# A change to a kernel

A Trainium2 kernel in raw Bass. Each change is traced through the code before it is run; then its result is given, and at the end why.

## The inputs

From the reference program:

~~~python
kernel_name = 'mk_early_fusion_d2_tok_img768_r4_1d703c'
~~~

The reference program's inputs, by name, type and shape:

~~~text
x: float32 [32, 3, 128, 128]
txt: float32 [32, 32, 192]
L0_tok_weight: float32 [192, 3, 16, 16]
L0_tok_move_bias: float32 [3]
L0_attn_Wq: float32 [192, 192]
L0_attn_bq: float32 [192]
L0_attn_Wk: float32 [192, 192]
L0_attn_bk: float32 [192]
L0_attn_Wv: float32 [192, 192]
L0_attn_bv: float32 [192]
L0_attn_Wo: float32 [192, 192]
L0_attn_bo: float32 [192]
L0_ffn_slots: float32 [64, 192]
L0_ffn_scale: float32 [64]
L0_ffn_fc1_weight: float32 [64, 192, 768]
L0_ffn_fc1_bias: float32 [64, 768]
L0_ffn_fc2_weight: float32 [64, 768, 192]
L0_ffn_fc2_bias: float32 [64, 192]
L0_ffn_norm_weight: float32 [192]
L1_attn_Wq: float32 [192, 192]
L1_attn_Wk: float32 [192, 192]
L1_attn_Wv: float32 [192, 192]
L1_ffn_Wr: float32 [192, 8]
L1_ffn_W1: float32 [8, 192, 768]
L1_ffn_b1: float32 [8, 768]
L1_ffn_W2: float32 [8, 768, 192]
L1_ffn_b2: float32 [8, 192]
~~~

## The kernel

This version passes the check below. Parts that the changes do not touch are left out, as marked.

~~~python
from contextlib import ExitStack
import itertools
import numpy as np
import concourse.bass as bass
from concourse import mybir
F32 = mybir.dt.float32
BF16 = mybir.dt.bfloat16
F32R = mybir.dt.float32r
ALU = mybir.AluOpType
ACT = mybir.ActivationFunctionType
AX = mybir.AxisListType
B = 32
T_IMG, T_TXT = 64, 32
T = T_IMG + T_TXT
D = 192
HALF = D // 2
PATCH, CIN = 16, 3
KP = CIN * PATCH * PATCH
KC = KP // 128
NH, DH = 12, 16
HH = NH // 2
# ... lines 22 to 27 stand in the diff
GS = 8
NGR = NS // GS
SC = 4
SH = NS // 2
KQ = D // 64
UNIT = 2 * KQ * F
NU = 6
PER = 4
NE = 8
NW1, NW2K = NE * F, NE * D
NW2 = FC * NW2K
# ... lines 39 to 42 left out
NTOK = B * T
# ... lines 44 to 47 left out
UNROLL = 4
def item(eng, sem, b, per=1):
    eng.wait_ge(sem, b * per + per)
def reused(eng, sem, b, depth, per=1):
    if not isinstance(b, int) or b >= depth:
        eng.wait_ge(sem, b * per - (depth - 1) * per)
def steps(eng, n, stages, unroll=UNROLL, depth=UNROLL):
    last = max(lag for _, lag in stages)
    first = -(-(last + depth) // unroll) * unroll
    for t in range(first):
        for stage, lag in stages:
            if t >= lag:
                stage(t - lag, (t - lag) % unroll)
    end = n // unroll
    with eng.Fori(first // unroll, end) as j:
        for u in range(unroll):
            for stage, lag in stages:
                stage(j * unroll + (u - lag), (u - lag) % unroll)
    for t in range(end * unroll, n + last):
        for stage, lag in stages:
            if t - lag < n:
                stage(t - lag, (t - lag) % unroll)
def few_steps(n, stages, unroll=2):
    for t in range(n + max(lag for _, lag in stages)):
        for stage, lag in stages:
            if 0 <= t - lag < n:
                stage(t - lag, (t - lag) % unroll)
# ... lines 75 to 86 left out
def build(nc, A):
    with ExitStack() as ctx:
        g = Prog(nc)
        def sem(name):
            return ctx.enter_context(nc.semaphore(name))
        def sb(name, shape, dt=F32):
            return ctx.enter_context(nc.sbuf_tensor(name, shape, dt))
        g.ident = sb("ident", [128, 128])
# ... lines 95 to 97 left out
        g.s_const = sem("s_const")
# ... lines 99 to 109 left out
        g.s_e, g.s_hi, g.s_lo, g.s_top, g.s_b1r = (sem(n) for n in ("s_e", "s_hi", "s_lo", "s_top", "s_b1r"))
        g.s_x = [sem(f"s_x{i}") for i in range(NX)]
        g.s_add = sem("s_add")
        g.s_ring = [sem(f"s_ring{i}") for i in range(NU)]
        psum = ctx.enter_context(nc.psum_tensor("psum", [128, 8, 512], F32))
        g.ps = psum
        with ExitStack() as lists:
            def small(name, shape):
                return lists.enter_context(nc.sbuf_tensor(name, shape, F32))
            with ExitStack() as layer0:
                def small0(name, shape):
                    return layer0.enter_context(nc.sbuf_tensor(name, shape, F32))
                g.ring.append(small0("ring_last", [128, UNIT])[:, :])
                g.nw = small0("nw", [T, D])
                g.slT = small0("slT", [HALF, 2, NS])
                with ExitStack() as weights:
# ... lines 126 to 132 stand in the diff
                    attention0(nc, A, g)
                soft_moe(nc, A, g)
            g.clear_sems()
            held.close()
            expert_weights(nc, g, held)
            g.lg = small("t_lg", [T, B, NE])
            g.colsum = small("t_colsum", [T, NE])
            g.iota, g.padrow = small("iota", [128, 128]), small("padrow", [128, 2])
            g.before, g.tokid = small("before", [T, T]), small("tokid", [T, B])
            g.s_rw = g.phase_sem("s_rw")
            attention1(nc, A, g)
# ... lines 144 to 146 left out
def layernorm_scale(eng_v, eng_s, g, s):
    st = g.stats
    mean, half_diff, var, sq = (g.lnt[:, i, :] for i in range(4))
    if eng_v is not None:
        v = eng_v
        v.tensor_tensor(mean, st[:, :, 1], st[:, :, 4], ALU.add).then_inc(s, 1)
        v.tensor_tensor(half_diff, st[:, :, 1], st[:, :, 4], ALU.subtract).then_inc(s, 1)
        v.tensor_tensor(var, st[:, :, 2], st[:, :, 5], ALU.add).then_inc(s, 1)
# ... lines 155 to 160 left out
        v.reciprocal(g.rstd[:, :], sq).then_inc(s, 1)
# ... lines 162 to 186 left out
def load_attention0(sp, A, g):
    w = g.a0
    sp.dma_start(w["sl"][:, :], A["slots"]).then_inc(g.s_slw, 16)
    sp.dma_start(w["sl_scale"][:, :], A["slot_scale"].unsqueeze(1)).then_inc(g.s_slw, 16)
    sp.dma_start(g.nw[:, :], A["norm_w"].unsqueeze(0).broadcast_to([T, D])).then_inc(g.s_slw, 16)
    sp.dma_start(w["wqk"][0:HALF, :, :], A["a0_wqk"][0:D, :].rearrange("(k p) n -> p k n", k=2)).then_inc(g.s_w0, 16)
    sp.dma_start(w["wqk"][HALF:HALF + 1, 1, :], A["a0_wqk"][D:D + 1, :]).then_inc(g.s_w0, 16)
    sp.dma_start(w["wv"][0:HALF, :, :], A["a0_wv"][0:D, :].rearrange("(k p) n -> p k n", k=2)).then_inc(g.s_w0, 16)
    sp.dma_start(w["wv"][HALF:HALF + 1, 1, :], A["a0_wv"][D:D + 1, :]).then_inc(g.s_w0, 16)
    sp.dma_start(w["wo"][:, :, :], A["a0_wo"].rearrange("(r p) n -> p r n", r=NG)).then_inc(g.s_w0, 16)
    sp.dma_start(w["bo"][:, :], A["a0_bo"].unsqueeze(0).broadcast_to([T, D])).then_inc(g.s_w0, 16)
    sp.dma_start(w["hmask"][:, :], A["head_mask"]).then_inc(g.s_w0, 16)
def embed(nc, A, g):
# ... lines 200 to 205 left out
    with ExitStack() as ctx:
        def sem(name):
            return g.phase_sem(name)
        def sb(name, shape, dt=F32):
            return ctx.enter_context(nc.sbuf_tensor(name, shape, dt))
# ... lines 211 to 216 left out
        ones = sb("ones_e", [128, 128])
        sf = sb("sf", [128, D])
        s_w, s_txt = sem("e_w"), sem("e_txt")
        s_x = [sem(f"e_x{c}") for c in range(NCH)]
        s_ones, s_wsign, s_wabs, s_sfps, s_sf = (sem(n) for n in ("e_ones", "e_wsign", "e_wabs", "e_sfps", "e_sf"))
        s_sign, s_row, s_edge, s_tile, s_out, s_stats, s_ln = (
            sem(n) for n in ("e_sign", "e_row", "e_edge", "e_tile", "e_out", "e_stats", "e_ln"))
        block = ctx.enter_context(nc.Block())
        @block.sync
        def _(sp):
            sp.dma_start(w_raw[:, :, :], A["tok_w"].rearrange("(k p) e -> p k e", p=128)).then_inc(s_w, 16)
            sp.dma_start(move[:, :], A["tok_move"]).then_inc(s_w, 16)
            sp.dma_start(keep[:, :], A["tok_keep"]).then_inc(s_w, 16)
# ... lines 230 to 236 left out
            sp.dma_start(g.ident[:, :], A["ident"]).then_inc(g.s_const, 16)
            load_attention0(sp, A, g)
        @block.gpsimd
        def _(pool):
            pool.memset(ones[:, :], 1.0 / KP).then_inc(s_ones, 1)
            pool.wait_ge(s_w, 48)
# ... lines 243 to 251 left out
        def _(act):
            act.wait_ge(s_w, 48)
# ... lines 254 to 261 left out
            layernorm_scale(None, act, g, s_ln)
        @block.tensor
        def _(pe):
            pe.wait_ge(s_ones, 1)
            pe.wait_ge(s_wabs, 1)
            for k in range(KC):
                mm = pe.matmul(g.ps[:, 7, 0:D], ones[:, :], w_raw[:, k, :], start=(k == 0), stop=(k == KC - 1))
# ... lines 269 to 279 left out
        def _(v):
# ... lines 281 to 284 left out
            def scale_tiles(c):
                for u in range(TPC):
                    v.wait_ge(s_tile, c * TPC + u + 1)
                    for i in range(2):
                        b = c * (2 * TPC) + 2 * u + i
                        v.tensor_tensor(g.h[0:T_IMG, bass.ds(b, 1), :],
                                        g.ps[64 * i:64 * i + 64, u, 0:D].unsqueeze(1),
                                        sf[64 * i:64 * i + 64, :].unsqueeze(1), ALU.mult).then_inc(s_out, 1)
# ... lines 293 to 297 left out
                    v.bn_stats(g.stats[:, bass.ds(c * SPC + i, 1), :].rearrange("p a s -> p (a s)"),
                               g.h[:, bass.ds(c * SPC + i, 1), :].rearrange("p a d -> p (a d)")).then_inc(s_stats, 1)
            v.wait_ge(s_stats, B)
            layernorm_scale(v, None, g, s_ln)
def attention0(nc, A, g):
    with ExitStack() as ctx:
        def sem(name):
            return g.phase_sem("a_" + name)
        def sb(name, shape, dt=F32):
            return ctx.enter_context(nc.sbuf_tensor("a_" + name, shape, dt))
        wqk, wv, wo, bo, hmask, sl, sl_scale = (
# ... lines 309 to 335 stand in the diff
        bank_qk = g.ps[0:HALF, 1, 0:4 * T].rearrange("p (m t) -> p m t", t=T)
        bank_oT = g.ps[:, 2, 0:NG * T].rearrange("p (r t) -> p r t", t=T)
# ... lines 338 to 344 stand in the diff
            for u in range(NU):
# ... lines 346 to 376 stand in the diff
            act.activation(sl_junk[:, :], sl[:, :], ACT.Square, accum_out=sl_n[:, 0:1]).then_inc(s_sl, 1)
# ... lines 378 to 383 stand in the diff
                act.activation(xT[0:HALF, i % 2, :, :],
                               bank_x[0:HALF, 0:2 * T].rearrange("p (k t) -> p k t", k=2), ACT.Copy).then_inc(s_xTs, 1)
# ... lines 386 to 393 stand in the diff
                act.activation(vv[:, i, :, 0:DH],
                               bank_x[0:T, 2 * T:2 * T + D].rearrange("p (h d) -> p h d", d=DH), ACT.Copy).then_inc(s_vs, 1)
            def exponent(b, i):
                item(act, s_sub, b)
                act.activation(p[:, i % 2, :, :], p[:, i % 2, :, :], ACT.Exp, scale=DH ** -0.5).then_inc(s_exp, 1)
            def p_copy(b, rounds):
                for r in rounds:
                    act.wait_ge(s_pTp, b * NG + r + 1)
                    reused(act, s_oTp, b, 1)
                    act.activation(pT[:, r, :, :], bank_pT[r].rearrange("p (h t) -> p h t", t=T),
                                   ACT.Copy).then_inc(s_pTs, 1)
            def p_copy_first(b, i):
# ... lines 406 to 417 stand in the diff
            def norm_input(b, i):
                reused(v, s_xTp, b, 2)
                v.tensor_scalar(xn[:, i % 2, :].unsqueeze(1), g.h[:, bass.ds(b, 1), :], g.rstd[:, bass.ds(b, 1)],
                                g.nmr[:, bass.ds(b, 1)], ALU.mult, ALU.add).then_inc(s_xn, 1)
            def residual(b, i):
                item(v, s_op, b)
                item(v, s_bo, b)
                hb = g.h[:, bass.ds(b, 1), :]
                v.tensor_tensor(hb, bank_out.unsqueeze(1), hb, ALU.add).then_inc(s_res, 1)
                v.wait_ge(s_res, b + 1)
                v.bn_stats(g.stats[:, bass.ds(b, 1), :].rearrange("p a s -> p (a s)"),
                           hb.rearrange("p a d -> p (a d)")).then_inc(s_st, 1)
            def maximum(b, i):
                item(v, s_sc, b)
                v.tensor_reduce(mx[:, i % 2, :].rearrange("p (r h) -> p r h", r=NG), scores, AX.X, ALU.max).then_inc(s_mx, 1)
            def subtract(b, i):
                item(v, s_mx, b)
                reused(v, s_pTp, b, 2, NG)
# ... lines 436 to 451 stand in the diff
            v.reciprocal(sl_n[:, 3:4], sl_n[:, 2:3]).then_inc(s_sl, 1)
            v.wait_ge(s_sl, 3)
# ... lines 454 to 460 stand in the diff
        def _(pe):
            pe.wait_ge(g.s_const, 16)
            pe.wait_ge(s_sl, 4)
            for k in range(2):
                mm = pe.transpose(slT_ps[:, k, :], sl[:, k * HALF:(k + 1) * HALF], g.ident[0:NS, 0:NS])
            mm.then_inc(s_slT, 1)
            pe.wait_ge(s_w, 7 * 16)
            pe.wait_ge(s_set, 1)
            pe.wait_ge(s_sl, 5)
            def transpose_x(b, i):
                item(pe, s_xn, b)
                reused(pe, s_vs, b, 1)
                for hf in range(2):
                    mm = pe.transpose(bank_x[0:HALF, hf * T:(hf + 1) * T], xn[:, i % 2, hf * HALF:(hf + 1) * HALF],
                                      g.ident[0:T, 0:T])
                mm.then_inc(s_xTp, 1)
            def project(b, i):
                item(pe, s_xTs, b)
                reused(pe, s_qks, b, 1)
                k = i % 2
                for m in range(4):
                    pe.matmul(bank_qk[:, m, :], wqk[0:HALF, 0, m * HALF:(m + 1) * HALF], xT[0:HALF, k, 0, :],
                              start=True, stop=False)
                    mm = pe.matmul(bank_qk[:, m, :], wqk[:, 1, m * HALF:(m + 1) * HALF], xT[:, k, 1, :],
                                   start=False, stop=True)
                mm.then_inc(s_qkp, 1)
# ... lines 487 to 499 stand in the diff
                    mm = pe.transpose(bank_pT[r][:, j * T:(j + 1) * T], p[:, i % 2, r * HG + j, :], g.ident[0:T, 0:T])
                mm.then_inc(s_pTp, 1)
# ... lines 502 to 515 stand in the diff
                reused(pe, s_res, b, 2)
                reused(pe, s_oTs, b, 1)
# ... lines 518 to 528 stand in the diff
                reused(pe, s_res, b, 1)
                for r in range(NG):
                    mm = pe.matmul(bank_out, oT[:, r, :], wo[:, r, :], start=(r == 0), stop=(r == NG - 1))
                mm.then_inc(s_op, 1)
            steps(pe, B, [(project, 1), (turn_first, 3), (score, 2), (transpose_x, 0), (attend, 3), (output, 4)])
def soft_moe(nc, A, g):
    with ExitStack() as ctx:
        def sb(name, shape, dt=F32):
            return ctx.enter_context(nc.sbuf_tensor("m_" + name, shape, dt))
        g.yT = sb("yT", [128, KQ, SH, B])
        g.combT = sb("combT", [128, B, T])
        dispatch(nc, A, g)
# ... lines 541 to 543 left out
def dispatch(nc, A, g):
# ... lines 545 to 547 left out
    with ExitStack() as ctx:
        def sem(name):
            return g.phase_sem("d_" + name)
        def sb(name, shape, dt=F32):
            return ctx.enter_context(nc.sbuf_tensor("d_" + name, shape, dt))
        u = sb("u", [T, B, D])
        junk = sb("junk", [T, D])
        xT = sb("xT", [HALF, 2, 2, 2, T])
# ... lines 556 to 566 left out
        (s_neg, s_u, s_sq, s_xTp, s_xTs, s_raw, s_ms, s_root, s_chain, s_scales, s_lg, s_lgT, s_cmx, s_csub, s_cexp,
         s_csum, s_crs, s_c, s_dmx, s_dsub, s_dexp, s_dsum, s_drs, s_d, s_dTp, s_cTp, s_dTs, s_cTs, s_yp, s_ys) = (
             sem(n) for n in ("neg", "u", "sq", "xTp", "xTs", "raw", "ms", "root", "chain", "scales", "lg", "lgT",
                              "cmx", "csub", "cexp", "csum", "crs", "c", "dmx", "dsub", "dexp", "dsum", "drs", "d",
                              "dTp", "cTp", "dTs", "cTs", "yp", "ys"))
        b_x = [g.ps[0:HALF, i, 0:4 * T].rearrange("p (b k t) -> p b k t", b=2, k=2) for i in range(2)]
# ... lines 573 to 583 left out
        def _(v):
# ... lines 585 to 589 left out
            with v.Fori(0, B // UNROLL) as j:
                for i in range(UNROLL):
                    b = j * UNROLL + i
                    v.scalar_tensor_tensor(u[:, bass.ds(b, 1), :], g.h[:, bass.ds(b, 1), :], neg_mean[:, bass.ds(b, 1)],
                                           g.nw[:, :].unsqueeze(1), ALU.add, ALU.mult).then_inc(s_u, 1)
            v.wait_ge(s_root, 1)
            v.reciprocal(in_scale[:, :], root[:, 0, :]).then_inc(s_chain, 1)
# ... lines 597 to 604 left out
            v.reciprocal(lg_scale[:, :], ss[:, :]).then_inc(s_chain, 1)
# ... lines 606 to 609 left out
            def logits(q, i):
# ... lines 611 to 614 left out
                v.tensor_reduce(cs[:, i, 0, :], lg[:, chunk(q), :], AX.X, ALU.max).then_inc(s_cmx, 1)
            def dispatch_max(q, i):
                item(v, s_lgT, q)
                v.tensor_reduce(dsm[:, i, 0, :], b_lgT, AX.X, ALU.max).then_inc(s_dmx, 1)
                item(v, s_dmx, q)
                reused(v, s_dTp, q, 2)
                v.tensor_tensor(dm[:, i, :, :], b_lgT, wide(dsm[:, i, 0, :], T), ALU.subtract).then_inc(s_dsub, 1)
            def combine_sum(q, i):
                item(v, s_cexp, q)
                v.tensor_reduce(cs[:, i, 1, :], lg[:, chunk(q), :], AX.X, ALU.add).then_inc(s_csum, 1)
                item(v, s_csum, q)
                reused(v, s_c, q, 2)
                v.reciprocal(cs[:, i, 2, :], cs[:, i, 1, :]).then_inc(s_crs, 1)
            def dispatch_sum(q, i):
                item(v, s_dexp, q)
                v.tensor_reduce(dsm[:, i, 1, :], dm[:, i, :, :], AX.X, ALU.add).then_inc(s_dsum, 1)
                item(v, s_dsum, q)
                reused(v, s_d, q, 2)
                v.reciprocal(dsm[:, i, 2, :], dsm[:, i, 1, :]).then_inc(s_drs, 1)
# ... lines 634 to 639 left out
        def _(pool):
            def combine_sub(q, i):
                item(pool, s_cmx, q)
                item(pool, s_lgT, q)
                pool.tensor_tensor(lg[:, chunk(q), :], lg[:, chunk(q), :], wide(cs[:, i, 0, :], NS),
                                   ALU.subtract).then_inc(s_csub, 1)
# ... lines 646 to 654 left out
        def _(act):
            act.wait_ge(s_ms, 1)
            act.activation(root[:, 0, :], t_ms[:, :], ACT.Sqrt).then_inc(s_root, 1)
            def x_copy(q, i):
                item(act, s_xTp, q)
                reused(act, s_raw, q, 2)
                act.activation(xT[:, i % 2, :, :, :], b_x[i % 2], ACT.Copy).then_inc(s_xTs, 1)
# ... lines 662 to 676 left out
            def turned_copy(q, i):
                item(act, s_cTp, q)
                act.activation(g.combT[:, chunk(q), :], b_cT, ACT.Copy).then_inc(s_cTs, 1)
            def y_copy(q, i):
                item(act, s_yp, q)
                act.activation(g.yT[:, :, :, chunk(q)].rearrange("p k s b -> p b k s"), b_y,
                               ACT.Copy).then_inc(s_ys, 1)
            few_steps(NQ, [(dispatch_exp, 1), (combine_exp, 1), (turned_copy, 2), (y_copy, 3)])
        @block.tensor
        def _(pe):
            def transpose_x(q, i):
# ... lines 688 to 693 left out
                mm.then_inc(s_xTp, 1)
# ... lines 695 to 720 left out
            def gather(q, i):
                item(pe, s_dTs, q)
                reused(pe, s_ys, q, 1)
                for b in range(CH):
                    for k in range(KQ):
                        for r in range(2):
                            mm = pe.matmul(b_y[64 * r:64 * r + 64, b, k, :], u[:, q * CH + b, 64 * k:64 * k + 64],
                                           dT[:, i, b, SH * r:SH * (r + 1)], start=True, stop=True,
                                           tile_position=(0, 64 * r))
# ... lines 730 to 732 left out
def slot_ffn(nc, A, g):
    with ExitStack() as ctx:
        def sem(name):
            return g.phase_sem("f_" + name)
        def sb(name, shape, dt=F32):
            return ctx.enter_context(nc.sbuf_tensor("f_" + name, shape, dt))
# ... lines 739 to 744 left out
        s_b1, s_b2, s_h1, s_hid_a, s_hid_v, s_hTp, s_hb, s_gelu, s_y2p, s_y2s = (
            sem(n) for n in ("b1", "b2", "h1", "hid_a", "hid_v", "hTp", "hb", "gelu", "y2p", "y2s"))
        s_y2 = [sem(f"y2_{i}") for i in range(2)]
# ... lines 748 to 752 left out
        def _(sp):
            sp.dma_start(b1[:, :, :, :], A["slot_b1"].rearrange("p (g k c) -> p g k c", g=NGR, k=NCK)).then_inc(s_b1, 16)
            for u in range(NU, NGR * PER):
# ... lines 756 to 761 left out
                if u == NU:
                    sp.dma_start(g.y2[NS:2 * NS, :, :], A["fc2_b"].unsqueeze(1).broadcast_to([NS, B, D])).then_inc(s_b2, 16)
            sp.wait_ge(s_b2, 16)
        @block.scalar
        def _(act):
            def evacuate(gr):
                for n in range(2):
# ... lines 769 to 771 left out
                    act.activation(hid[:, 0, n * N2:(n + 1) * N2], b_h[n][0], ACT.Copy).then_inc(s_hid_a, 1)
# ... lines 773 to 791 left out
        def _(v):
# ... lines 793 to 798 left out
            def add_bias(gr):
# ... lines 800 to 820 left out
        def _(pe):
            def landed(u):
                pe.wait_ge(g.s_ring[u % NU], 16 * (u // NU + 1))
            def first(gr):
# ... lines 825 to 830 left out
                for n in range(2):
                    for k in range(KQ):
                        for c in range(SC):
                            for r in range(2):
                                rows = slice(64 * r, 64 * r + 64)
# ... lines 836 to 867 left out
def combine(nc, A, g):
    NB = 8
    with ExitStack() as ctx:
        def sem(name):
            return g.phase_sem("c_" + name)
        s_mm, s_res, s_st, s_ln = (sem(n) for n in ("mm", "res", "st", "ln"))
        block = ctx.enter_context(nc.Block())
        @block.tensor
        def _(pe):
            for b in range(B):
                if b >= NB:
                    pe.wait_ge(s_res, b - NB + 1)
                pe.matmul(g.ps[0:T, b % NB, 0:D], g.combT[:, b, :], g.y2[:, b, :], start=True, stop=True).then_inc(s_mm, 1)
        @block.vector
        def _(v):
            for b in range(B + 1):
                if b < B:
                    v.wait_ge(s_mm, b + 1)
                    v.tensor_tensor(g.h[:, b, :], g.ps[0:T, b % NB, 0:D], g.h[:, b, :], ALU.add).then_inc(s_res, 1)
                if b >= 1:
                    v.wait_ge(s_res, b)
                    v.bn_stats(g.stats[:, b - 1, :], g.h[:, b - 1, :]).then_inc(s_st, 1)
            v.wait_ge(s_st, B)
# ... lines 891 to 894 left out
def attention1(nc, A, g):
    with ExitStack() as ctx:
        def sem(name):
            return g.phase_sem("b_" + name)
        def sb(name, shape, dt=F32):
            return ctx.enter_context(nc.sbuf_tensor("b_" + name, shape, dt))
# ... lines 901 to 904 left out
        mask = sb("mask", [T, T])
        xn = sb("xn", [T, 2, D])
        xT = sb("xT", [HALF, 2, 2, T])
        vv = sb("vv", [T, 4, D])
# ... lines 909 to 912 left out
        pT = sb("pT", [T, 2, T])
        sc = sb("sc", [T, 4, 4])
# ... lines 915 to 917 left out
        ones = sb("ones", [HALF, T])
        s_keep, s_hTp, s_hTs, s_gp, s_gs, s_ones, s_cs = (
            sem(n) for n in ("keep", "hTp", "hTs", "gp", "gs", "ones", "cs"))
        (s_w, s_xn, s_xTp, s_xTs, s_qk, s_v, s_vs, s_ra, s_rot, s_rTp, s_rTs, s_sc, s_msk, s_mx, s_nm, s_exp, s_rs,
         s_pTp, s_pTs, s_o, s_res, s_st, s_ln) = (sem(n) for n in (
# ... lines 923 to 938 left out
        def _(sp):
            sp.dma_start(wqkv[:, :, :], A["a1_wqkv"].rearrange("(k p) n -> p k n", k=2)).then_inc(s_w, 16)
            sp.dma_start(cos[:, :], A["rope_cos"]).then_inc(s_w, 16)
            sp.dma_start(sin[:, :], A["rope_sin"]).then_inc(s_w, 16)
            sp.dma_start(nsin[:, :], A["rope_nsin"]).then_inc(s_w, 16)
            sp.dma_start(mask[:, :], A["causal"]).then_inc(s_w, 16)
            sp.dma_start(wr[:, :, :], A["moe_wr"].rearrange("(k p) e -> p k e", k=2)).then_inc(s_w, 16)
            sp.dma_start(g.iota[:, :], A["iota"]).then_inc(g.s_rw, 16)
            sp.dma_start(g.padrow[:, :], A["padrow"]).then_inc(g.s_rw, 16)
            sp.dma_start(g.before[:, :], A["before"]).then_inc(g.s_rw, 16)
            sp.dma_start(g.tokid[:, :], A["tokid"]).then_inc(g.s_rw, 16)
            sp.dma_start(g.flat[:, 0:NW], A["moe_w"]).then_inc(g.s_e, 16)
        @block.vector
        def _(v):
            v.wait_ge(s_w, 6 * 16)
            def norm_input(b, i):
                reused(v, s_xTp, b, 2)
                v.tensor_scalar(xn[:, i % 2, :].unsqueeze(1), g.h[:, bass.ds(b, 1), :], g.rstd[:, bass.ds(b, 1)],
                                g.nmr[:, bass.ds(b, 1)], ALU.mult, ALU.add).then_inc(s_xn, 1)
# ... lines 958 to 966 left out
            def soften(b, i):
# ... lines 968 to 972 left out
                v.tensor_reduce(sc[:, i, 0:1], p[:, k, :], AX.X, ALU.max).then_inc(s_mx, 1)
                item(v, s_mx, b)
                v.tensor_scalar(sc[:, i, 1:2], sc[:, i, 0:1], -SCALE, None, ALU.mult).then_inc(s_nm, 1)
            def inverse(b, i):
                item(v, s_exp, b)
                v.reciprocal(sc[:, i, 3:4], sc[:, i, 2:3]).then_inc(s_rs, 1)
            def residual(b, i):
# ... lines 980 to 983 left out
                v.scalar_tensor_tensor(hn[:, i, :].unsqueeze(1), b_o.unsqueeze(1), sc[:, i, 3:4], g.h[:, bass.ds(b, 1), :],
                                       ALU.mult, ALU.add).then_inc(s_res, 1)
            def statistics(b, i):
                item(v, s_res, b)
                v.bn_stats(g.stats[:, bass.ds(b, 1), :].rearrange("p a s -> p (a s)"), hn[:, i, :]).then_inc(s_st, 1)
            def gate_copy(b, i):
                item(v, s_gp, b)
                v.tensor_copy(g.lg[:, bass.ds(b, 1), :], b_g.unsqueeze(1)).then_inc(s_gs, 1)
# ... lines 992 to 1015 left out
        def _(act):
            def x_copy(b, i):
                item(act, s_xTp, b)
                reused(act, s_v, b, 2)
                act.activation(xT[:, i % 2, :, :], b_x, ACT.Copy).then_inc(s_xTs, 1)
            def r_copy(b, i):
                item(act, s_rTp, b)
                reused(act, s_sc, b, 2)
                act.activation(qkT[:, i % 2, :, :], b_rT, ACT.Copy).then_inc(s_rTs, 1)
            def p_copy(b, i):
                item(act, s_pTp, b)
                reused(act, s_o, b, 2)
                act.activation(pT[:, i % 2, :], b_pT, ACT.Copy).then_inc(s_pTs, 1)
            def v_copy(b, i):
                item(act, s_v, b)
                reused(act, s_o, b, 4)
                act.activation(vv[:, i, :], b_v, ACT.Copy).then_inc(s_vs, 1)
            def exponent(b, i):
                item(act, s_nm, b)
                reused(act, s_res, b, 4)
                act.activation(p[:, i % 2, :], p[:, i % 2, :], ACT.Exp, scale=SCALE, bias=sc[:, i, 1:2],
                               accum_out=sc[:, i, 2:3]).then_inc(s_exp, 1)
            def h_copy(b, i):
                item(act, s_hTp, b)
                reused(act, s_gp, b, 2)
                act.activation(hT[:, i % 2, :, :], b_hT, ACT.Copy).then_inc(s_hTs, 1)
            def split_high(b, i):
# ... lines 1043 to 1045 left out
                if 0 <= n < len(g.pieces):
                    _, full, hi, _ = g.pieces[n]
                    act.activation(hi, full, ACT.Copy).then_inc(g.s_hi, 1)
            def tail_top(b, i):
                n = b - SPLIT_AT
                if 0 <= n < len(g.pieces) and g.pieces[n][0]:
                    _, _, hi, lo = g.pieces[n]
                    act.wait_ge(g.s_lo, n + 1)
                    act.activation(lo[0:64], hi[0:64].bitcast(F32), ACT.Copy).then_inc(g.s_top, 1)
# ... lines 1055 to 1059 left out
        def _(pe):
            pe.wait_ge(s_w, 6 * 16)
            pe.wait_ge(s_ones, 1)
# ... lines 1063 to 1065 left out
            def transpose_x(b, i):
# ... lines 1067 to 1070 left out
                mm.then_inc(s_xTp, 1)
            def transpose_qk(b, i):
# ... lines 1073 to 1076 left out
                mm.then_inc(s_rTp, 1)
            def transpose_p(b, i):
                item(pe, s_exp, b)
                reused(pe, s_pTs, b, 1)
                pe.transpose(b_pT, p[:, i % 2, :], g.ident[0:T, 0:T]).then_inc(s_pTp, 1)
# ... lines 1082 to 1092 left out
            def score(b, i):
# ... lines 1094 to 1097 left out
                mm.then_inc(s_sc, 1)
            def attend(b, i):
# ... lines 1100 to 1102 left out
                pe.matmul(b_o, pT[:, i % 2, :], vv[:, i, :], start=True, stop=True).then_inc(s_o, 1)
# ... lines 1104 to 1118 left out
def route(nc, A, g):
    with ExitStack() as ctx:
        def sem(name):
            return g.phase_sem("r1_" + name)
        def sb(name, shape, dt=F32):
            return ctx.enter_context(nc.sbuf_tensor("r1_" + name, shape, dt))
        iota, padrow, before, tokid = g.iota, g.padrow, g.before, g.tokid
        ones = sb("ones", [T, 256])
        key = sb("key", [T, B, NE])
        oh = sb("oh", [T, 2, B, NE])
        both = sb("both", [T, B, NE])
# ... lines 1130 to 1145 left out
        s_b1, s_b1h, s_b1l = sem("b1"), sem("b1h"), sem("b1l")
# ... lines 1147 to 1154 left out
        s_h, s_zero, s_norm, s_tab = (sem(n) for n in ("h", "zero", "norm", "tab"))
        s_ones, s_v, s_d, s_ex, s_both, s_pre, s_occ, s_info, s_ohp, s_part, s_chi, s_clo, s_list = (
            sem(n) for n in ("ones", "v", "d", "ex", "both", "pre", "occ", "info", "ohp", "part", "chi", "clo", "list"))
# ... lines 1158 to 1163 left out
        def _(sp):
# ... lines 1165 to 1169 left out
            rows = A["xtab"][0:NTOK, :].rearrange("(b t) d -> t b d", t=T)
            for q in range(4):
                sp.wait_ge(s_norm, (q + 1) * B // 4)
                part = slice(q * B // 4, (q + 1) * B // 4)
                sp.dma_start(rows[:, part, 0:D], g.h[:, part, :]).then_inc(s_tab, 16)
                sp.dma_start(rows[:, part, D:DX], g.h[:, part, 2 * 64:D]).then_inc(s_tab, 16)
# ... lines 1176 to 1178 left out
        def _(pool):
            pool.memset(ones[:, :], 1.0).then_inc(s_ones, 1)
            pool.memset(zero[:, :], 0.0).then_inc(s_zero, 1)
            pool.wait_ge(s_b1h, 1)
            pool.tensor_tensor(b1_lo[:, :], b1s[:, :], b1_hi[:, :].bitcast(F32), ALU.subtract).then_inc(s_b1l, 1)
            pool.wait_ge(s_b1l, 1)
            pool.wait_ge(g.s_lo, len(g.pieces))
            pool.wait_ge(g.s_top, sum(p[0] for p in g.pieces))
# ... lines 1187 to 1190 left out
            for q in range(NP):
# ... lines 1192 to 1196 left out
                pool.tensor_tensor(info[:, q % 2, :, 3, :], occ, c_lo[:, q // half, cols].bitcast(F32).unsqueeze(
                    2).broadcast_to([T, PART, NTILES]), ALU.mult).then_inc(s_info, 1)
        @block.scalar
        def _(act):
# ... lines 1201 to 1203 left out
            act.activation(b1_hi[:, :], b1s[:, :], ACT.Copy).then_inc(s_b1h, 1)
            act.wait_ge(s_h, 16)
            with act.Fori(0, B // UNROLL) as j:
                for i in range(UNROLL):
                    hb = g.h[:, bass.ds(j * UNROLL + i, 1), :]
                    act.activation(hb, hb, ACT.Identity, scale=g.rstd[:, bass.ds(j * UNROLL + i, 1)],
                                   bias=g.nmr[:, bass.ds(j * UNROLL + i, 1)]).then_inc(s_norm, 1)
            act.wait_ge(s_tab, 10 * 16)
            for _, full, hi, _ in g.late_pieces:
                act.activation(hi, full, ACT.Copy).then_inc(g.s_hi, 1)
        @block.vector
        def _(v):
            done = [0]
            def link(ins):
                done[0] += 1
                ins.then_inc(s_v, 1)
# ... lines 1220 to 1222 left out
            v.wait_ge(g.s_rw, 64)
            v.wait_ge(s_ones, 1)
# ... lines 1225 to 1238 left out
            v.tensor_tensor(ex[:, :], m[:, 1, :], m[:, 0, :], ALU.subtract).then_inc(s_d, 1)
# ... lines 1240 to 1273 left out
            v.tensor_tensor(c_lo[:, :, :], c[:, :, :], c_hi[:, :, :].bitcast(F32), ALU.subtract).then_inc(s_clo, 1)
# ... lines 1275 to 1296 left out
        def _(pe):
# ... lines 1298 to 1300 left out
            pe.matmul(b_cnt, ones[:, 0:T], flat, start=True, stop=True).then_inc(s_pre, 1)
# ... lines 1302 to 1308 left out
def expert_tiles(nc, A, g):
    with ExitStack() as ctx:
        def sem(name):
            return g.phase_sem("x_" + name)
        def sb(name, shape, dt=F32):
            return ctx.enter_context(nc.sbuf_tensor("x_" + name, shape, dt))
# ... lines 1315 to 1324 left out
        (s_b2, s_mem, s_one, s_lo_v, s_xTp, s_xh, s_xl, s_h1, s_r0, s_r1, s_hTp, s_hh, s_hl, s_y, s_ya, s_ys) = (
            sem(n) for n in ("b2", "mem", "one", "lo_v", "xTp", "xh", "xl", "h1", "r0", "r1", "hTp", "hh", "hl", "y", "ya",
# ... lines 1327 to 1337 left out
        def _(sp):
            sp.dma_start(b2[:, :, :], A["moe_b2"].unsqueeze(0).broadcast_to([128, NE, D])).then_inc(s_b2, 16)
        @block.gpsimd
        def _(pool):
# ... lines 1342 to 1345 left out
            for t in range(NTILES + 4):
                if t < NTILES:
                    if t >= NX:
                        pool.wait_ge(s_xTp, t - NX + 1)
# ... lines 1350 to 1352 left out
                if t == NX - 1:
                    for n in on_pool:
                        pool.wait_ge(g.s_hi, n_early + n + 1)
                        _, full, hi, lo = g.late_pieces[n]
                        pool.tensor_tensor(lo, full, hi.bitcast(F32), ALU.subtract).then_inc(g.s_lo, 1)
# ... lines 1358 to 1367 left out
        def _(act):
            def x_copy(i, u):
                item(act, s_xTp, i)
                reused(act, s_h1, i, 1, 2)
                act.activation(x_hi[:, :, :], b_x, ACT.Copy).then_inc(s_xh, 1)
# ... lines 1373 to 1376 left out
            def turn_copy(i, u):
                reused(act, s_y, i, 1)
                for n in range(2):
                    act.wait_ge(s_hTp, i * 2 + n + 1)
                    act.activation(h_hi[:, 3 * n:3 * n + 3, :], b_hT[n], ACT.Copy).then_inc(s_hh, 1)
            def weigh(i, u):
                item(act, s_ya, i)
                act.activation(ys[:, u % 2, :], ys[:, u % 2, :], ACT.Copy,
                               scale=g.cw[:, bass.ds(i, 1)]).then_inc(s_ys, 1)
            steps(act, NTILES, [(relu, 1), (x_copy, 0), (turn_copy, 1), (weigh, 2)])
        @block.vector
        def _(v):
            for n in on_vector:
                v.wait_ge(g.s_hi, n_early + n + 1)
                _, full, hi, lo = g.late_pieces[n]
                v.tensor_tensor(lo, full, hi.bitcast(F32), ALU.subtract).then_inc(s_lo_v, 1)
            v.wait_ge(s_b2, 16)
            def x_rest(i, u):
                item(v, s_xh, i)
                v.tensor_tensor(x_lo[:, 0, :], b_x[:, 0, :], x_hi[:, 0, :].bitcast(F32), ALU.subtract)
                v.tensor_tensor(x_lo[0:64, 1, :], b_x[0:64, 1, :], x_hi[0:64, 1, :].bitcast(F32),
                                ALU.subtract).then_inc(s_xl, 1)
# ... lines 1399 to 1402 left out
            def turn_rest(i, u):
                for n in range(2):
                    v.wait_ge(s_hh, i * 2 + n + 1)
                    v.tensor_tensor(h_lo[:, 3 * n:3 * n + 3, :], b_hT[n], h_hi[:, 3 * n:3 * n + 3, :].bitcast(F32),
                                    ALU.subtract).then_inc(s_hl, 1)
            def add_bias(i, u):
# ... lines 1409 to 1416 left out
        def _(pe):
# ... lines 1418 to 1427 left out
            def transpose_x(i, u):
# ... lines 1429 to 1433 left out
                for k in range(2):
                    mm = pe.transpose(b_x[:, k, :], xg[:, u, k * 128:(k + 1) * 128], g.ident[:, :])
                mm.then_inc(s_xTp, 1)
            def first(i, u):
# ... lines 1438 to 1441 left out
                for n in range(2):
                    for m, (x, k, w, rows) in enumerate(terms):
                        mm = pe.matmul(b_h[n], x[0:rows, k, :], weights(w, rows, e, slice(n * N2, (n + 1) * N2)),
                                       start=(m == 0), stop=(m == len(terms) - 1))
                    mm.then_inc(s_h1, 1)
            def turn(i, u):
# ... lines 1448 to 1450 left out
                for n in range(2):
                    for k in range(3):
                        c = 3 * n + k
                        mm = pe.transpose(b_hT[n][:, k, :], hid[:, c * 128:(c + 1) * 128], g.ident[:, :])
                    mm.then_inc(s_hTp, 1)
            def second(i, u):
# ... lines 1457 to 1461 left out
                for k in range(FC):
                    pe.wait_ge(s_hl, i * 2 + k // 3 + 1)
                    for m, (h, w) in enumerate(((h_hi, g.w_lo[k]), (h_hi, g.w_hi[k]), (h_lo, g.w_hi[k]))):
                        mm = pe.matmul(b_y[u % 2], h[:, k, :], weights(w, 128, e, slice(0, D)),
                                       start=(k == 0 and m == 0), stop=(k == FC - 1 and m == 2))
                mm.then_inc(s_y, 1)
            steps(pe, NTILES, [(pick, 0), (transpose_x, 0), (second, 2), (turn, 1), (first, 0)])
def lay_out(i):
    a = {k: np.asarray(v) for k, v in i.items()}
    x = a["x"]
    xs = np.zeros_like(x)
    xs[:, :, 1:, 1:] = x[:, :, :-1, :-1]
    n = 128 // PATCH
    xs = xs.reshape(B, CIN, n, PATCH, n, PATCH).transpose(3, 5, 1, 0, 2, 4).reshape(KC, 128, B * n * n)
    w = a["L0_tok_weight"].transpose(2, 3, 1, 0).reshape(KP, D)
    kw = (np.arange(KP) // CIN) % PATCH
    q = {
        "x_patches": xs,
        "txt": a["txt"],
        "tok_w": w,
# ... lines 1482 to 1488 stand in the diff
        "a0_bo": a["L0_attn_bo"],
    }
    q.update({"norm_w": a["L0_ffn_norm_weight"], "slots": a["L0_ffn_slots"], "slot_scale": a["L0_ffn_scale"],
              "fc2_b": a["L0_ffn_fc2_bias"]})
    w1 = a["L0_ffn_fc1_weight"].reshape(2, NGR, 2, 2, KQ, 64, F)
    q["slot_w1"] = w1.transpose(1, 2, 0, 5, 3, 4, 6).reshape(2 * NGR, 128, UNIT)
    w2 = a["L0_ffn_fc2_weight"].reshape(2, NGR, SC, FC, 128, D)
    q["slot_w2"] = w2.transpose(1, 0, 4, 2, 3, 5).reshape(2 * NGR, 128, UNIT)
    q["slot_b1"] = a["L0_ffn_fc1_bias"].reshape(2, NGR, SC, FC, 128).transpose(4, 1, 0, 3, 2).reshape(128, NS * FC)
    theta = np.float32(10000.0) ** (-2.0 * np.arange(D // 2, dtype=np.float32) / np.float32(D))
    angle = np.arange(T, dtype=np.float32)[:, None] * theta[None, :].astype(np.float32)
    cos, sin = np.cos(angle).astype(np.float32), np.sin(angle).astype(np.float32)
    q["rope_cos"] = np.tile(np.repeat(cos, 2, axis=1), (1, 2))
    q["rope_sin"] = np.tile(sin, (1, 2))
    q["rope_nsin"] = -q["rope_sin"]
    q["causal"] = np.where(np.tril(np.ones((T, T), bool)), 0.0, -1e30).astype(np.float32)
    q["a1_wqkv"] = np.concatenate([a["L1_attn_Wq"], a["L1_attn_Wk"], a["L1_attn_Wv"]], 1)
    q.update({"moe_wr": a["L1_ffn_Wr"], "moe_b1": a["L1_ffn_b1"], "moe_b2": a["L1_ffn_b2"]})
    w1, w2 = a["L1_ffn_W1"].transpose(1, 0, 2).reshape(D, NW1), a["L1_ffn_W2"]
    q["moe_w"] = np.concatenate([w1[:128], np.concatenate([w1[128:], w1[128:]], 0),
                                 w2.reshape(NE, FC, 128, D).transpose(2, 1, 0, 3).reshape(128, NW2)], 1)
    q["iota"] = np.tile(np.arange(128, dtype=np.float32), (128, 1))
    pad = NTOK + np.arange(128, dtype=np.float32)
    q["padrow"] = np.stack([pad, -pad], 1)
# ... lines 1513 to 1519 stand in the diff
    A = {k: nc.dram_tensor(f"in_{k}", v.shape, mybir.dt.from_np(v.dtype), kind="ExternalInput").ap()
         for k, v in arrays.items()}
    A["out"] = nc.dram_tensor("out_h", (NTOK + 128, D), F32, kind="ExternalOutput").ap()
    A["xtab"] = nc.dram_tensor("xtab", (NTOK + 128, DX), F32, kind="Internal").ap()
    return A
def kernel(**inputs):
    import concourse.bacc as bacc
    from concourse.bass_utils import run_bass_kernel_spmd as run
    arrays = lay_out(inputs)
    nc = bacc.Bacc("TRN2", target_bir_lowering=False, num_devices=1)
    build(nc, declare(nc, arrays))
    r = run(nc, [{f"in_{k}": v for k, v in arrays.items()}], core_ids=[0])
    return r.results[0]["out_h"][:NTOK].reshape(B, T, D)
~~~

## The check

Each version is built for the chip and then run in the instruction-level simulator with its race detector on. The run must end, and the outputs must be finite and agree with the reference within bounds. A version can fail by a data race, a semaphore race, a deadlock, NaN or inf, wrong values, a read of memory that it has not written, or a refusal by the build. The simulator fills memory that was never written with NaN and refuses most reads of bytes that still belong to an earlier tile.

## Change 1, to the kernel above

~~~diff
--- before.py
+++ after.py
@@ -22,6 +22,9 @@
 HPAD = 32
 HG = 128 // HPAD
 NG = NH // HG
+SUMS_LANE = [DH + lane % DH for lane in range(HPAD)]
+def head_at(r, s):
+    return HH * (s // 2) + 2 * r + s % 2
 NS = 64
 F = 768
 FC = F // 128
@@ -126,7 +129,7 @@
                     def weight(name, shape):
                         return weights.enter_context(nc.sbuf_tensor("a_" + name, shape, F32))
                     g.a0 = dict(wqk=weight("wqk", [HALF + 1, 2, 2 * D]), wv=weight("wv", [HALF + 1, 2, D]),
-                                wo=weight("wo", [128, NG, D]), bo=weight("bo", [T, D]), hmask=weight("hmask", [HALF, HH]),
+                                wo=weight("wo", [128, NG, D]), bo=weight("bo", [T, D]), hmask=weight("hmask", [HALF, 2]),
                                 sl=weight("sl", [NS, D]), sl_scale=weight("sl_scale", [NS, 1]))
                     g.s_w0, g.s_slw = g.phase_sem("a_w"), g.phase_sem("a_slw")
                     embed(nc, A, g)
@@ -309,27 +312,23 @@
             g.a0[n] for n in ("wqk", "wv", "wo", "bo", "hmask", "sl", "sl_scale"))
         xn = sb("xn", [T, 2, D])
         xT = sb("xT", [HALF + 1, 2, 2, T])
-        qk = sb("qk", [HALF, 2, 4, T])
-        kb = sb("kb", [HALF, 2, 2, HH, T])
+        qT = sb("qT", [HALF, 2, 2, T])
+        kT = sb("kT", [HALF, 2, 2, 2, T])
         vv = sb("vv", [T, 4, NH, HPAD])
         p = sb("p", [T, 2, NH, T])
         pT = sb("pT", [T, NG, HG, T])
         oT = sb("oT", [128, NG, T])
-        rw = sb("rw", [T, 2, NH, HPAD])
-        rT = sb("rT", [128, NG, T])
-        ones = sb("ones", [T, NH])
+        sums = sb("sums", [128, NG, T])
         sl_junk = sb("sl_junk", [NS, D])
         sl_n = sb("sl_n", [NS, 4])
         mx = sb("mx", [T, 2, NH])
-        sm = sb("sm", [T, 2, NH])
-        rs = sb("rs", [T, 2, NH])
         s_w, s_slw = g.s_w0, g.s_slw
-        s_set, s_vset, s_ones = sem("set"), sem("vset"), sem("ones")
-        s_xn, s_bo, s_xTp, s_xTs, s_qkp, s_vp, s_qks, s_vs, s_kb = (
-            sem(n) for n in ("xn", "bo", "xTp", "xTs", "qkp", "vp", "qks", "vs", "kb"))
-        s_sc, s_mx, s_sub, s_exp, s_sum, s_rs, s_rw = (sem(n) for n in ("sc", "mx", "sub", "exp", "sum", "rs", "rw"))
-        s_pTp, s_pTs, s_rTp, s_rTs, s_oTp, s_oTs, s_op, s_res, s_st, s_ln = (
-            sem(n) for n in ("pTp", "pTs", "rTp", "rTs", "oTp", "oTs", "op", "res", "st", "ln"))
+        s_set, s_vset = sem("set"), sem("vset")
+        s_xn, s_bo, s_xTp, s_xTs, s_qkp, s_vp, s_qks, s_vs = (
+            sem(n) for n in ("xn", "bo", "xTp", "xTs", "qkp", "vp", "qks", "vs"))
+        s_sc, s_mx, s_sub, s_exp, s_sum = (sem(n) for n in ("sc", "mx", "sub", "exp", "sum"))
+        s_pTp, s_pTs, s_oTp, s_oTs, s_op, s_res, s_st, s_ln = (
+            sem(n) for n in ("pTp", "pTs", "oTp", "oTs", "op", "res", "st", "ln"))
         s_sl, s_slroot, s_slT = (sem(n) for n in ("sl", "slroot", "slT"))
         slT_ps = g.ps[0:HALF, 7, 0:2 * NS].rearrange("p (k s) -> p k s", k=2)
         bank_x = g.ps[:, 0, :]
@@ -338,7 +337,6 @@
         bank_out = g.ps[0:T, 2, NG * T:NG * T + D]
         scores = g.ps[0:T, 3:6, 0:HG * T].rearrange("p r (h t) -> p r h t", t=T)
         bank_pT = [g.ps[0:T, 6 + r % 2, 0:HG * T] for r in range(NG)]
-        bank_rT = g.ps[:, 7, 0:NG * T].rearrange("p (r t) -> p r t", t=T)
         block = ctx.enter_context(nc.Block())
         @block.sync
         def _(sp):
@@ -346,31 +344,15 @@
                 load_unit(sp, A, g, u)
         @block.gpsimd
         def _(pool):
-            pool.memset(ones[:, :], 1.0).then_inc(s_ones, 1)
-            pool.memset(vv[:, :, :, :], 0.0).then_inc(s_vset, 1)
-            pool.wait_ge(s_ones, 1)
+            pool.memset(vv[:, :, :, :], 1.0).then_inc(s_vset, 1)
+            pool.wait_ge(s_vset, 1)
             pool.memset(xT[HALF:HALF + 1, :, 1, :], 1.0).then_inc(s_set, 1)
             pool.wait_ge(s_w, 7 * 16)
             def add_bias(b, i):
                 item(pool, s_xn, b)
                 hb = g.h[:, bass.ds(b, 1), :]
                 pool.tensor_tensor(hb, hb, bo[:, :].unsqueeze(1), ALU.add).then_inc(s_bo, 1)
-            def block_diagonal(b, i):
-                item(pool, s_qks, b)
-                reused(pool, s_sc, b, 2)
-                k = i % 2
-                for hf in range(2):
-                    ins = pool.tensor_tensor(
-                        kb[:, k, hf, :, :], qk[:, k, 2 + hf, :].unsqueeze(1).broadcast_to([HALF, HH, T]),
-                        hmask[:, :].unsqueeze(2).broadcast_to([HALF, HH, T]), ALU.mult)
-                ins.then_inc(s_kb, 1)
-            def widen(b, i):
-                item(pool, s_rs, b)
-                reused(pool, s_rTp, b, 2)
-                k = i % 2
-                pool.tensor_tensor(rw[:, k, :, :], rs[:, k, :].unsqueeze(2).broadcast_to([T, NH, HPAD]),
-                                   ones[:, :].unsqueeze(2).broadcast_to([T, NH, HPAD]), ALU.mult).then_inc(s_rw, 1)
-            steps(pool, B, [(add_bias, 0), (widen, 3), (block_diagonal, 1)])
+            steps(pool, B, [(add_bias, 0)])
         @block.scalar
         def _(act):
             act.wait_ge(s_slw, 48)
@@ -378,6 +360,7 @@
             act.wait_ge(s_sl, 1)
             act.activation(sl_n[:, 1:2], sl_n[:, 0:1], ACT.Sqrt).then_inc(s_slroot, 1)
             act.wait_ge(s_vset, 1)
+            act.wait_ge(s_w, 7 * 16)
             def x_copy(b, i):
                 item(act, s_xTp, b)
                 reused(act, s_vp, b, 2)
@@ -386,8 +369,10 @@
             def qk_copy(b, i):
                 item(act, s_qkp, b)
                 reused(act, s_sc, b, 2)
-                reused(act, s_kb, b, 2)
-                act.activation(qk[:, i % 2, :, :], bank_qk, ACT.Copy).then_inc(s_qks, 1)
+                act.activation(qT[:, i % 2, :, :], bank_qk[:, 0:2, :], ACT.Copy)
+                for par in range(2):
+                    ins = act.activation(kT[:, i % 2, :, par, :], bank_qk[:, 2:4, :], ACT.Copy, scale=hmask[:, par:par + 1])
+                ins.then_inc(s_qks, 1)
             def v_copy(b, i):
                 item(act, s_vp, b)
                 reused(act, s_oTp, b, 4)
@@ -406,12 +391,8 @@
                 p_copy(b, (0, 1))
             def p_copy_last(b, i):
                 p_copy(b, (2,))
-            def r_copy(b, i):
-                item(act, s_rTp, b)
-                reused(act, s_oTs, b, 1)
-                act.activation(rT[:, :, :], bank_rT, ACT.Copy).then_inc(s_rTs, 1)
-            steps(act, B, [(exponent, 3), (qk_copy, 1), (v_copy, 1), (p_copy_first, 3), (x_copy, 0), (p_copy_last, 3),
-                           (r_copy, 3)])
+            steps(act, B, [(exponent, 3), (qk_copy, 1), (v_copy, 1), (p_copy_first, 3), (x_copy, 0),
+                           (p_copy_last, 3)])
             layernorm_scale(None, act, g, s_ln)
         @block.vector
         def _(v):
@@ -436,16 +417,14 @@
                 v.tensor_tensor(p[:, i % 2, :, :].rearrange("p (r h) t -> p r h t", r=NG), scores,
                                 mx[:, i % 2, :].rearrange("p (r h) -> p r h", r=NG).unsqueeze(3).broadcast_to([T, NG, HG, T]),
                                 ALU.subtract).then_inc(s_sub, 1)
-            def row_sum(b, i):
-                item(v, s_exp, b)
-                v.tensor_reduce(sm[:, i % 2, :], p[:, i % 2, :, :], AX.X, ALU.add).then_inc(s_sum, 1)
-                item(v, s_sum, b)
-                v.reciprocal(rs[:, i % 2, :], sm[:, i % 2, :]).then_inc(s_rs, 1)
             def divide(b, i):
                 item(v, s_oTp, b)
-                item(v, s_rTs, b)
                 reused(v, s_op, b, 1)
-                v.tensor_tensor(oT[:, :, :], bank_oT, rT[:, :, :], ALU.mult).then_inc(s_oTs, 1)
+                v.stream_shuffle(sums[:, :, :], bank_oT, SUMS_LANE).then_inc(s_sum, 1)
+                v.wait_ge(s_sum, 2 * b + 1)
+                v.reciprocal(sums[:, :, :], sums[:, :, :]).then_inc(s_sum, 1)
+                v.wait_ge(s_sum, 2 * b + 2)
+                v.tensor_tensor(oT[:, :, :], bank_oT, sums[:, :, :], ALU.mult).then_inc(s_oTs, 1)
             v.wait_ge(s_slroot, 1)
             v.tensor_scalar(sl_n[:, 2:3], sl_n[:, 1:2], EPS, None, ALU.max).then_inc(s_sl, 1)
             v.wait_ge(s_sl, 2)
@@ -454,7 +433,7 @@
             v.tensor_scalar(sl[:, :], sl[:, :], sl_n[:, 3:4], sl_scale[:, 0:1], ALU.mult, ALU.mult).then_inc(s_sl, 1)
             v.wait_ge(s_slT, 1)
             v.tensor_copy(g.slT[:, :, :], slT_ps).then_inc(s_sl, 1)
-            steps(v, B, [(divide, 4), (row_sum, 3), (residual, 5), (norm_input, 0), (maximum, 2), (subtract, 2)])
+            few_steps(B, [(divide, 4), (residual, 5), (norm_input, 0), (maximum, 2), (subtract, 2)], UNROLL)
             v.wait_ge(s_st, B)
             layernorm_scale(v, None, g, s_ln)
         @block.tensor
@@ -487,13 +466,14 @@
                 pe.matmul(bank_x[0:T, 2 * T:2 * T + D], xT[0:HALF, k, 0, :], wv[0:HALF, 0, :], start=True, stop=False)
                 pe.matmul(bank_x[0:T, 2 * T:2 * T + D], xT[:, k, 1, :], wv[:, 1, :], start=False, stop=True).then_inc(s_vp, 1)
             def score(b, i):
-                item(pe, s_kb, b)
+                item(pe, s_qks, b)
                 reused(pe, s_sub, b, 1)
-                k = i % 2
-                q = [qk[:, k, hf, :] for hf in range(2)]
-                for hf, h0, n, r, c in ((0, 0, 4, 0, 0), (0, 4, 2, 1, 0), (1, 0, 2, 1, 2), (1, 2, 4, 2, 0)):
-                    mm = pe.matmul(g.ps[0:T, 3 + r, c * T:(c + n) * T], q[hf],
-                                   kb[:, k, hf, h0:h0 + n, :].rearrange("p h t -> p (h t)"), start=True, stop=True)
+                for hf in range(2):
+                    for r in range(NG):
+                        rows = slice(HPAD * r, HPAD * r + HPAD)
+                        mm = pe.matmul(g.ps[0:T, 3 + r, 2 * hf * T:2 * (hf + 1) * T], qT[rows, i % 2, hf, :],
+                                       kT[rows, i % 2, hf, :, :].rearrange("p a t -> p (a t)"), start=True, stop=True,
+                                       tile_position=(HPAD * r, 0))
                 mm.then_inc(s_sc, 1)
             def turn(b, i, r):
                 for j in range(HG):
@@ -502,14 +482,13 @@
             def values(b, i, r):
                 pe.wait_ge(s_pTs, b * NG + r + 1)
                 for j in range(HG):
-                    mm = pe.matmul(bank_oT[HPAD * j:HPAD * (j + 1), r, :], vv[:, i, r * HG + j, :], pT[:, r, j, :],
+                    mm = pe.matmul(bank_oT[HPAD * j:HPAD * (j + 1), r, :], vv[:, i, head_at(r, j), :], pT[:, r, j, :],
                                    start=True, stop=True, tile_position=(0, HPAD * j))
                 return mm
             def turn_first(b, i):
                 item(pe, s_exp, b)
                 reused(pe, s_pTs, b, 1, NG)
                 turn(b, i, 0)
-                reused(pe, s_rTs, b, 1)
                 turn(b, i, 1)
             def attend(b, i):
                 item(pe, s_vs, b)
@@ -518,11 +497,6 @@
                 values(b, i, 0)
                 turn(b, i, 2)
                 values(b, i, 1)
-                pe.wait_ge(s_rw, b + 1)
-                for r in range(NG):
-                    mm = pe.transpose(bank_rT[:, r, :], rw[:, i % 2, r * HG:(r + 1) * HG, :].rearrange("p h w -> p (h w)"),
-                                      g.ident[0:T, 0:T])
-                mm.then_inc(s_rTp, 1)
                 values(b, i, 2).then_inc(s_oTp, 1)
             def output(b, i):
                 item(pe, s_oTs, b)
@@ -1482,7 +1456,7 @@
         "tok_move": np.tile(a["L0_tok_move_bias"], KP // CIN).reshape(KC, 128).T,
         "tok_keep": (kw != 0).astype(np.float32).reshape(KC, 128).T,
         "ident": np.eye(128, dtype=np.float32),
-        "head_mask": np.kron(np.eye(HH), np.ones((DH, 1))).astype(np.float32),
+        "head_mask": np.kron(np.ones((HH // 2, 1)), np.kron(np.eye(2), np.ones((DH, 1)))).astype(np.float32),
         "a0_wqk": np.concatenate([np.concatenate([a["L0_attn_Wq"], a["L0_attn_Wk"]], 1),
                                   np.concatenate([a["L0_attn_bq"], a["L0_attn_bk"]])[None]], 0),
         "a0_wv": np.concatenate([a["L0_attn_Wv"], a["L0_attn_bv"][None]], 0),
@@ -1513,7 +1487,7 @@
     q["before"] = np.triu(np.ones((T, T), np.float32), 1)
     q["tokid"] = (np.arange(T)[:, None] + T * np.arange(B)[None, :]).astype(np.float32)
     wo = np.zeros((NH, HPAD, D), np.float32)
-    wo[:, :DH] = a["L0_attn_Wo"].reshape(NH, DH, D)
+    wo[:, :DH] = a["L0_attn_Wo"].reshape(NH, DH, D)[[head_at(r, s) for r in range(NG) for s in range(HG)]]
     q["a0_wo"] = wo.reshape(NH * HPAD, D)
     return {k: np.ascontiguousarray(v) for k, v in q.items()}
 def declare(nc, arrays):
~~~

### Trace

1. Hunks in order.
- H1: adds `SUMS_LANE = [16 + lane % 16]` (32 entries) and `head_at(r, s)`.
- H2: `hmask` goes from [96, 6] to [96, 2].
- H3: `qk`, `kb`, `rw`, `rT`, `ones`, `sm`, `rs` go; `qT` [96,2,2,96], `kT` [96,2,2,2,96], `sums` [128,3,96] come; `s_ones`, `s_kb`, `s_rs`, `s_rw`, `s_rTp`, `s_rTs` go.
- H4: `bank_rT` (bank 7) goes.
- H5: Pool sets `vv` to 1.0; `block_diagonal` and `widen` go.
- H6: ACT waits `s_w >= 112`.
- H7: `qk_copy` becomes three activations out of bank 1.
- H8: `r_copy` goes.
- H9: `row_sum` goes; `divide` becomes shuffle, reciprocal, multiply, counting on `s_sum`.
- H10: the vector stages run under `few_steps`.
- H11: `score` becomes six row-tiled matmuls into banks 3 to 5.
- H12: `values` uses `head_at`; the `s_rTs` wait goes.
- H13: the `rw` transposes and the `s_rw` wait go.
- H14, H15: host `head_mask` and `wo` order.

2. Head mapping. Half `hf` of q and k holds heads 6hf to 6hf+5, 16 rows each. Rows 32r to 32r+31 hold heads 6hf+2r and 6hf+2r+1. `head_mask[p, par]` is 1 where (p//16)%2 == par. So bank 3+r, column block s = 2hf+par, holds head 6(s//2)+2r+s%2, which is `head_at(r, s)`. For r=0: 0, 1, 6, 7; r=1: 2, 3, 8, 9; r=2: 4, 5, 10, 11. `p[r*HG+j]`, `pT[r, j]`, `vv[head_at(r, j)]` and `wo` row block r*4+s all name the same head.

3. Row sums. `v_copy` writes only `vv[..., 0:DH]`, so columns 16 to 31 stay 1.0. Partitions 32j+16 to 32j+31 of `bank_oT` then hold the sum of the exponentials for each query. The shuffle copies lane 16+lane%16 into every lane, so all 128 partitions of `sums` are written and positive (the maximum term gives 1). Padding rows of `oT` become 1.0 and meet the zero rows of `wo`. The first read of `vv` in `attend` follows `s_vs`, which follows ACT's `wait_ge(s_vset, 1)`. The values agree.

4. Operands. `divide`'s multiply has one PSUM input and one SBUF input, as before. `hmask[:, par:par + 1]` is a [96,1] fp32 SBUF scale on `Copy`, the form of `weigh`, written by a DMA on `s_w0`; seven DMAs give 112, the value H6 waits for. Whether `stream_shuffle` takes a 128-partition PSUM source: the Trainium skill, page "VectorE: DVE Perf Modes", lists the op with a PSUM column at 1×; the builder's own checks are not printed. This remains a small refusal risk.

5. Row tiles and banks. Row tile r starts at partition 32r in both operands and writes bank 3+r only, columns 0:192 and 192:384. The Trainium skill, page "PSUM — Partial Sum Buffer", forbids different row tiles in one bank at once; here each has its own, and both matmuls of a bank share a row tile. Each has `start=True, stop=True`, so cleared bits harm nothing. `reused(pe, s_sub, b, 1)` keeps the writes behind `subtract(b-1)`, which waited on `maximum(b-1)`.

6. `qk_copy` has one increment on the third activation. `score(b)` reads `qT` from the first. ScalarE's queue is strict FIFO by that same page, and the three write disjoint bytes; `x_rest` covers a pair with one last increment in this way. Slot reuse: b=2 waits `s_sc >= 1`, b=31 waits `s_sc >= 30`, so `score(b-2)` is done. `project(b+1)` waits `s_qks >= b+1` before bank 1 is rewritten. Closed.

7. `divide` by hand. b=0: waits `s_oTp >= 1`; shuffle gives `s_sum` 1, reciprocal 2, multiply gives `s_oTs` 1. b=1: waits `s_oTp >= 2`, `s_op >= 1`; values 3, 4. b=31: 63, 64. Does the shuffle of b overwrite `sums` under the multiply of b-1? `s_op >= b` means `output(b-1)` ended, which began after `item(pe, s_oTs, b-1)`. That line closes it. Bank 2: `attend(b+1)` waits `s_oTs >= b+1` before rewriting. `residual(b-1)` reads `bank_out` on the same engine as `divide(b)`, and `output(b)` waits for both.

8. Bank 7 after the removed waits. `bank_pT` is banks 6, 7, 6. `turn(b, i, 1)` writes bank 7; its only earlier reader is now `p_copy(b-1)` round 1, covered by `reused(pe, s_pTs, b, 1, NG)`, `s_pTs >= 3b`. `slT_ps` is covered by `pe.wait_ge(s_sl, 5)`. No loss here.

9. Waits that left with `row_sum`. It read `p` on the vector engine after `item(v, s_exp, b)`. `subtract(b)` writes `p` slot b%2 after `s_pTp >= 3b-3`, so all three turns of b-2 are done, and those waited on `s_exp`. `p` is ordered.

10. Does `maximum(b)` overwrite `mx[:, b%2]` under the read by `subtract(b-2)`? It waits `s_sc >= b+1`. `score(b)` waited `s_sub >= b`, the increment of `subtract(b-1)`, later than `subtract(b-2)`. Closed through `reused(pe, s_sub, b, 1)`. `norm_input`'s `xn` reuse waits `s_xTp`, unchanged.

11. `h` accesses. `residual(b)` waits `s_bo`, and `add_bias(b)` waits `s_xn`, unchanged. Pool's `steps` with lag 0: first = 4, trips 0 to 3 static, `Fori(1, 8)` covers 4 to 31, empty tail. 32 increments on `s_bo`.

12. `few_steps(B, ..., UNROLL)`: t from 0 to 36, each stage for b 0 to 31 with i = b%4; `reused` skips b < depth. Waits are static and equal to the loop form.

13. Deadlock? At step t the order is PE: project(t-1), turn_first(t-3), score(t-2), transpose_x(t), attend(t-3), output(t-4); ACT: exponent(t-3), qk_copy(t-1), v_copy(t-1), p_copy_first(t-3), x_copy(t), p_copy_last(t-3); vector: divide(t-4), residual(t-5), norm_input(t), maximum(t-2), subtract(t-2). The new wait, `score(t-2)` on `qk_copy(t-2)`, is met in ACT step t-1; it replaces the longer route through `s_kb`. `divide(t-4)` needs attend(t-4) and output(t-5), both PE step t-1. `output(t-4)` needs `divide(t-4)`, first in vector step t. All other changes remove waits, and the `s_sum` waits are self-met. No cycle.

14. Pool start: the `xT` ones row is set after `s_vset`, and PE waits `s_set`. Space: `kb` alone was 9,216 B per partition; `qT`, `kT`, `sums` take 1,536 + 3,072 + 1,152 B. The total shrinks.

15. Weighing. The mapping, sums, semaphore counts and bank use all close on printed lines. The riskiest new access is the shuffle's read of `bank_oT` and rewrite of `sums`, closed by `item(v, s_oTp, b)` and `reused(v, s_op, b, 1)`. What remains is a possible refusal of the shuffle form or of the 96-column row tile, then a report on `qT` read behind the shared increment. None is shown by the code, so the version is expected to pass.

Verdict before the run: it passes the check (chance of passing: 74 in 100).

### Result

The version passed the check. It also gave the right result on a Trainium2 chip.

## Why change 1 passed

A near version failed with a data race:

~~~text
PsumBankConflict: PSUM bank conflict (core 0): DVE READ(psum) and the earlier PE WRITE(psum) both use PSUM bank 2, partitions 0-31, and nothing orders them: the earlier instruction is PE instruction #223 and engine DVE is only synchronized with PE instructions through #220.
Prior Instruction I-1724 :  PE Matmult out=[dt.float32@psum_set+1312:[[4096, 96], [1, 192]]] in=[dt.float32@a_wo_set+384:[[576, 128], [1, 192]], dt.float32@a_oT_set+192:[[288, 128], [1, 96]]] start_tensor_calc=False stop_tensor_calc=True tile_size=(128, 128) tile_position=(0, 0)  update:S[a_op]++1
[cut]
~~~

From that version to this one:

~~~diff
--- before.py
+++ after.py
@@ -420,9 +420,9 @@
             def divide(b, i):
                 item(v, s_oTp, b)
+                reused(v, s_op, b, 1)
                 v.stream_shuffle(sums[:, :, :], bank_oT, SUMS_LANE).then_inc(s_sum, 1)
                 v.wait_ge(s_sum, 2 * b + 1)
                 v.reciprocal(sums[:, :, :], sums[:, :, :]).then_inc(s_sum, 1)
                 v.wait_ge(s_sum, 2 * b + 2)
-                reused(v, s_op, b, 1)
                 v.tensor_tensor(oT[:, :, :], bank_oT, sums[:, :, :], ALU.mult).then_inc(s_oTs, 1)
             v.wait_ge(s_slroot, 1)
~~~

`bank_oT` (columns 0:288) and `bank_out` (288:480) both lie in PSUM bank 2. PE's stage list ends `(attend, 3), (output, 4)`, so `output(b-1)` is issued after `attend(b)`. `item(v, s_oTp, b)` therefore does not cover those three matmuls. Only `reused(v, s_op, b, 1)`, meaning `s_op >= b`, does. The change makes `stream_shuffle` the first read of bank 2 in `divide`, so that wait has to stand above it.

The near version had the wait just above the multiply. Its message names a write at `psum_set+1312` (2·512 + 288, `bank_out`) with `a_wo_set+384` and `a_oT_set+192`. That is r = 2 of `output`, which updates `a_op`. DVE was synchronized through #220 and the write is #223. This fits #220 as the `s_oTp` matmul followed by three `output` matmuls. The reader is cut from the message; the shuffle is the only DVE read of bank 2 that the moved wait passes over.

The deciding rule is in the message and in the Trainium skill, page "PSUM — Partial Sum Buffer": two engines may not touch one bank × quadrant at once, even on disjoint columns. By that page, colliding reads mostly return wrong data. The near version on a chip: not run.

The trace in hindsight. Step 15 named the right line, `reused(v, s_op, b, 1)`, but step 7 gave a reason for it that is true and not the deciding one. It tied the line to the rewrite of `sums`, which `item(v, s_oTp, b)` already covers because `attend(b)` waits `s_oTs >= b`. No step set the shuffle's read against the write of `output(b-1)` into bank 2.

Step 13 is false in "All other changes remove waits": `act.wait_ge(s_w, 7 * 16)` and `pool.wait_ge(s_vset, 1)` are new. Seven DMAs and one memset meet them.

Step 4 left the shuffle's legality open and leaned on `weigh`; step 6 leaned partly on `x_rest`. The result settles the PSUM-source shuffle, the row tiles and the shared `s_qks` increment.

To carry over. When a new PSUM read is put at the head of a stage, list every PE write into the same bank × quadrant, disjoint columns included. Check that a wait covering the latest such write in PE's issue order stands above the new read, not only above the old one.
